# A change to a kernel

A Trainium2 kernel in raw Bass. Each change is traced through the code before it is run; then its result is given, and at the end why.

## The inputs

From the reference program:

~~~python
kernel_name = 'mk_seq_postln_d1_jaxref_r8_9f6494'
_drawn_inputs = setup_inputs
def setup_inputs(seed: int=0):
    np.random.seed(seed)
    _w = jnp.asarray
    def _L0_attn_setup():
        import jax, jax.numpy as jnp
        import numpy as np
        import math
        DIM = 128
        NUM_HEADS = 16
        HEAD_DIM = DIM // NUM_HEADS
        BATCH = 4
        SEQ = 512
        def _feature_map(x, R):
            x = x / math.sqrt(HEAD_DIM)
            proj = jnp.einsum('bhnd,dm->bhnm', x, R)
            sq_norm = jnp.sum(x * x, axis=-1, keepdims=True)
            return jnp.exp(proj - 0.5 * sq_norm)
        key = jax.random.key(seed)
        ks = jax.random.split(key, 10)
        s = 1.0 / math.sqrt(DIM)
        return {'x': jax.random.normal(ks[0], (BATCH, SEQ, DIM), dtype=jnp.float32), 'Wq': jax.random.normal(ks[1], (DIM, DIM), dtype=jnp.float32) * s, 'bq': jax.random.normal(ks[2], (DIM,), dtype=jnp.float32) * 0.01, 'Wk': jax.random.normal(ks[3], (DIM, DIM), dtype=jnp.float32) * s, 'bk': jax.random.normal(ks[4], (DIM,), dtype=jnp.float32) * 0.01, 'Wv': jax.random.normal(ks[5], (DIM, DIM), dtype=jnp.float32) * s, 'bv': jax.random.normal(ks[6], (DIM,), dtype=jnp.float32) * 0.01, 'Wo': jax.random.normal(ks[7], (DIM, DIM), dtype=jnp.float32) * s, 'bo': jax.random.normal(ks[8], (DIM,), dtype=jnp.float32) * 0.01, 'R': jax.random.normal(ks[9], (HEAD_DIM, HEAD_DIM), dtype=jnp.float32) * 0.4}
    _L0_attn_in = _L0_attn_setup()
    def _L0_ffn_setup():
        import jax, jax.numpy as jnp
        import numpy as np
        E, H, I, K = (8, 128, 256, 2)
        B, S = (4, 256)
        key = jax.random.key(seed)
        k1, k2, k3, k4 = jax.random.split(key, 4)
        x = jax.random.normal(k1, (B, S, H), dtype=jnp.float32)
        router_w = jax.random.uniform(k2, (E, H), dtype=jnp.float32, minval=-1.0, maxval=1.0) / np.sqrt(H).astype(np.float32)
        w13 = jax.random.normal(k3, (E, H, 2 * I), dtype=jnp.float32) * 0.02
        w2 = jax.random.normal(k4, (E, I, H), dtype=jnp.float32) * 0.02
        return {'x': x, 'router_w': router_w, 'w13': w13, 'w2': w2}
    _L0_ffn_in = _L0_ffn_setup()
    _d = {'L0_attn_x': _L0_attn_in['x'], 'L0_attn_Wq': _L0_attn_in['Wq'], 'L0_attn_bq': _L0_attn_in['bq'], 'L0_attn_Wk': _L0_attn_in['Wk'], 'L0_attn_bk': _L0_attn_in['bk'], 'L0_attn_Wv': _L0_attn_in['Wv'], 'L0_attn_bv': _L0_attn_in['bv'], 'L0_attn_Wo': _L0_attn_in['Wo'], 'L0_attn_bo': _L0_attn_in['bo'], 'L0_attn_R': _L0_attn_in['R'], 'L0_ffn_router_w': _L0_ffn_in['router_w'], 'L0_ffn_w13': _L0_ffn_in['w13'], 'L0_ffn_w2': _L0_ffn_in['w2']}
    _x0 = _d['L0_attn_x']
    _d['L0_attn_x'] = jax.random.normal(jax.random.fold_in(jax.random.key(seed), 1), (32, 256, 128), dtype=_x0.dtype)
    del _x0
    return _d
def setup_inputs(seed=0):
    import zlib
    import numpy as np
    out = dict(_drawn_inputs(seed))
    spreads = {}
    factors = {'L0_attn_bq': 8.0,
     'L0_attn_bk': 8.0,
     'L0_attn_bo': 8.0,
     'L0_ffn_router_w': 8.0,
     'L0_ffn_w13': 8.0,
     'L0_ffn_w2': 8.0}
    for name, (base, spread) in spreads.items():
        noise = np.random.default_rng([zlib.crc32(name.encode()), seed]).standard_normal(out[name].shape)
        drawn = base * np.exp(spread * noise) if base else spread * noise
        out[name] = jnp.asarray(drawn.astype(out[name].dtype))
    for name, factor in factors.items():
        out[name] = (out[name] * factor).astype(out[name].dtype)
    return out
~~~

## The kernel

This version passes the check below. Parts that the changes do not touch are left out, as marked.

~~~python
from contextlib import ExitStack
import numpy as np
import concourse.bass as bass
from concourse import mybir
ALU = mybir.AluOpType
ACT = mybir.ActivationFunctionType
F32 = mybir.dt.float32
F32R = mybir.dt.float32r
BF16 = mybir.dt.bfloat16
U32 = mybir.dt.uint32
I32 = mybir.dt.int32
AX_X = mybir.AxisListType.X
P = 128
DIM = 128
HEADS = 16
HEAD_DIM = DIM // HEADS
BATCHES, SEQ = 32, 256
TOKENS = BATCHES * SEQ
EXPERTS = 8
INNER = 256
TOP_K = 2
LN_EPS = 1e-5
GT = 4
GROUPS = TOKENS // (GT * P)
TILES = TOKENS // P
HALVES = 2
HALF_GROUPS = GROUPS // HALVES
CONSTANTS = 10
PAYLOAD = 4
ROW = DIM + PAYLOAD
CHOICES = TOP_K * TOKENS
HALF_CHOICES = CHOICES // HALVES
UNROLL = 12
BLOCKS = -(-(HALF_CHOICES // P + EXPERTS - 1) // UNROLL) * UNROLL
REGION = TOKENS // HALVES + P
HALF_ROWS = EXPERTS * REGION + UNROLL * P
FILLS = HALVES * (EXPERTS + UNROLL)
TURNS = HALVES * BLOCKS // UNROLL
LEAD = 4
Q, K, QR, KR = range(4)
HALF_PAIRS = HALF_GROUPS // 2
QUADS = HALF_GROUPS // 4
FIRST_PAIRS = TURNS // 2 + 1
def moe_kernel(nc, x, weights_fold, weights_rest, w13, w2, out):
    with ExitStack() as ctx:
        def sb(name, shape, dt=F32):
            return ctx.enter_context(nc.sbuf_tensor(name, shape, dt))
        def bank(name, shape, dt=F32):
            return ctx.enter_context(nc.psum_tensor(name, shape, dt))
        def sem(name):
            return ctx.enter_context(nc.semaphore(name))
        sorted_rows = nc.dram_tensor("sorted_rows", [HALVES * HALF_ROWS, ROW], F32, kind="Internal").ap()
        expert_out = nc.dram_tensor("expert_out", [CHOICES + FILLS * P, DIM], F32, kind="Internal").ap()
        fold_s = sb("fold_s", [P, 3 * DIM + 2])
        r_s, wq_s, wk_s = (fold_s[:, n * DIM:(n + 1) * DIM] for n in range(3))
        bq_s, bk_s = fold_s[:, 3 * DIM:3 * DIM + 1], fold_s[:, 3 * DIM + 1:3 * DIM + 2]
        rest_s = sb("rest_s", [P, 6 * DIM + EXPERTS])
        wvT_s, woT_s, bv_s, bo_s = (rest_s[:, n * DIM:(n + 1) * DIM] for n in range(2, 6))
        router_in = rest_s[:, 6 * DIM:6 * DIM + EXPERTS]
        router_s = sb("router_s", [P, EXPERTS])
# ... lines 61 to 67 left out
        blk_r = sb("blk_r", [P, P])
        proj_hi = sb("proj_hi", [P, 4, DIM], F32R)
        proj_lo = sb("proj_lo", [P, 4, DIM], F32R)
        bqr, bkr = sb("bqr", [P, 1]), sb("bkr", [P, 1])
        before = sb("before", [P, P], BF16)
        ones_b = sb("ones_b", [P, P], BF16)
        bo_split = sb("bo_split", [P, GT, DIM], BF16)
        bo_rest = sb("bo_rest", [P, 2, DIM])
# ... lines 76 to 150 left out
        def pair_in(b):
            return w13_s[:, 2 * b:2 * b + 2, :]
# ... lines 153 to 157 left out
        B = [bank(f"bank{n}", [P, 512]) for n in range(8)]
        fold_in, rest_in, xg_in = sem("fold_in"), sem("rest_in"), sem("xg_in")
# ... lines 160 to 168 left out
        c_pool, c_dve, c_pe, c_act = sem("c_pool"), sem("c_dve"), sem("c_pe"), sem("c_act")
# ... lines 170 to 186 left out
        def x_group(n):
            return x_all[:, n * GT:(n + 1) * GT, :].rearrange("p (h t) d -> p h t d", h=2)
        def live(g):
            return not isinstance(g, int) or 0 <= g < GROUPS
        def first(g):
            return isinstance(g, int) and g == 0
        def blocks_start(i):
            return isinstance(i, int) and i == GROUPS + 1
        def bc(ap, axis, shape):
            return ap.unsqueeze(axis).to_broadcast(shape)
        def constants_stand(eng):
            eng.wait_ge(c_dve, CONSTANTS)
        def known(eng, value):
            return value if isinstance(value, int) else eng.compute_val(value)
        def stage_a_turns(eng, turn):
            def straight(lo, hi, h):
                for i in range(lo, hi):
                    turn(i, h, i % 2)
            def pairs(lo, hi, h):
                with eng.Fori(lo, hi, 2) as i:
                    turn(i, h, lo % 2)
                    turn(i + 1, h, (lo + 1) % 2)
            straight(-1, 4, 0)
            pairs(4, HALF_GROUPS + 2, 0)
            straight(HALF_GROUPS + 2, HALF_GROUPS + 3, 0)
            pairs(HALF_GROUPS + 3, GROUPS - 1, 1)
            straight(GROUPS - 1, GROUPS + 3, 1)
        block = ctx.enter_context(nc.Block())
        @block.sync
        def _(sp):
            x_in_v = x_in[:, :, :].rearrange("p (h t) d -> p h t d", h=2)
            sp.dma_start(x_in_v, x_tok[0]).then_inc(xg_in, 16)
            sp.dma_start(fold_s[:, :], weights_fold).then_inc(fold_in, 16)
            sp.dma_start(rest_s[:, :], weights_rest).then_inc(rest_in, 16)
            sp.dma_start(w13_s[:, :, :], w13).then_inc(w13_in, 16)
            sp.wait_ge(pe_xT, 1)
# ... lines 223 to 230 left out
            def load_groups(lo, hi):
                with sp.Fori(lo, hi) as n:
                    group = x_tok[bass.ds(n, 1)].rearrange("n p h t d -> (n p) h t d")
                    constants_stand(sp)
                    sp.wait_ge(pe_xT, n)
                    sp.dma_start(x_in_v, group).then_inc(xg_in, 16)
            def fill(h):
                sp.wait_ge(fill_ready, h + 1)
                for s in scattered:
                    sp.wait_ge(s, (h + 1) * (16 * HALF_CHOICES // P // 2))
                starts = nc.values_load_multi_w_load_instructions(
                    fill_at[0:1, h, :], (mybir.EngineType.SP,), min_val=0, max_val=HALVES * HALF_ROWS - P,
                    skip_runtime_bounds_check_because="a region has a block's rows to spare")[1]
                for e in range(EXPERTS):
                    sp.dma_start(sorted_rows[bass.ds(starts[e], P), :], fill_rows[:, h * EXPERTS + e, :]
                                 ).then_inc(filled[h], 16)
# ... lines 247 to 256 left out
            def load_pair(b, g, again):
                if again is not None:
                    read = known(sp, again)
                    constants_stand(sp)
                    sp.wait_ge(f_add, read)
                src = pair[g] if isinstance(g, int) else \
                    pair[bass.ds(g, 1)].rearrange("n p h e -> (n p) h e")
                sp.dma_start(pair_in(b), src).then_inc(pair_loaded[b], 16)
# ... lines 265 to 304 left out
        def _(pool):
# ... lines 306 to 327 left out
            for h in range(HALVES):
                nc.gpsimd.iota(region_i[:, h, :], [[REGION, EXPERTS]], h * HALF_ROWS, 0)
                nc.gpsimd.iota(blk_row_i[:, h, :], [[P, BLOCKS]], h * HALF_ROWS, 0)
            nc.gpsimd.iota(blk_i[:, :], [[1, BLOCKS]], 0, 0).then_inc(c_pool, 1)
            nc.gpsimd.memset(fill_rows[:, :, :], 0.0).then_inc(c_pool, 1)
            pool.wait_ge(c_pool, 9)
            nc.gpsimd.tensor_copy(fill_rows[:, :, DIM:DIM + 1], fill_i[:, :].unsqueeze(2)).then_inc(fill_rows_ready, 1)
            def turn(i, h, par):
                c, d = i - 2, i - 3
                def scatter(t, k):
                    pool.indirect_dma_start(
                        out=sorted_rows[:, :],
                        out_offset=bass.IndirectOffsetOnAxis(
                            ap=slots[:, 1 - par, t, k:k + 1], axis=0),
                        in_=rows_now[:, 1 - par, t, :],
                        in_offset=None).then_inc(scattered[1 - par], 16)
                if live(c):
                    pool.wait_ge(dv_eps, c + 1)
                    nc.gpsimd.tensor_tensor(rstd[:, :], var_eps[:, :], minus_half[:, :], ALU.pow).then_inc(pl_rstd, 1)
                if live(d):
                    ready = known(pool, d + 1)
                    constants_stand(pool)
                    pool.wait_ge(dv_slot, ready)
                    pool.wait_ge(dv_pay, ready)
                    for t in range(GT):
                        scatter(t, 0)
                        scatter(t, 1)
            pool.wait_ge(c_dve, CONSTANTS)
            stage_a_turns(pool, turn)
            def inverse_std(b, g, again):
                if again is not None:
                    pool.wait_ge(f_fin, again)
                pool.wait_ge(f_eps, g + 1)
                nc.gpsimd.tensor_tensor(rstd2[:, b, :], var_eps2[:, b, :], minus_half[:, :],
                                        ALU.pow).then_inc(f_rstd, 1)
# ... lines 363 to 379 left out
            with pool.Fori(1, HALF_PAIRS) as m:
                store_turn(m + FIRST_PAIRS, m)
            store_turn(TURNS - 1)
            pool.wait_ge(f_fin, HALF_GROUPS)
            with pool.Fori(QUADS, 2 * QUADS) as q:
                for b in range(4):
                    inverse_std(b, 4 * q + b, 4 * q + b - 3)
        @block.scalar
        def _(act):
            act.wait_ge(rest_in, 16)
            nc.scalar.activation(proj_hi[:, Q:K + 1, :], rest_s[:, 0:2 * DIM].rearrange("p (n d) -> p n d", n=2),
                                 ACT.Copy).then_inc(c_act, 1)
            nc.scalar.activation(router_s[:, :], router_in, ACT.Copy, scale=2.0).then_inc(c_act, 1)
            act.wait_ge(c_pe, 2)
            nc.scalar.activation(proj_hi[:, QR, :], B[0][:, 0:P], ACT.Copy).then_inc(c_act, 1)
            nc.scalar.activation(proj_hi[:, KR, :], B[1][:, 0:P], ACT.Copy).then_inc(c_act, 1)
            nc.scalar.activation(bqr[:, :], B[0][:, P:P + 1], ACT.Copy).then_inc(c_act, 1)
            nc.scalar.activation(bkr[:, :], B[1][:, P:P + 1], ACT.Copy).then_inc(c_act, 1)
            act.wait_ge(c_act, 6)
            def round_weights(experts):
                for e in experts:
                    nc.scalar.activation(w13_hi[:, e, :], w13_s[:, e, :], ACT.Copy, scale=2.0).then_inc(w13_h, 1)
            def round_x(j, u):
                act.wait_ge(d_xT, j + 1)
                nc.scalar.activation(blk_xT_hi[:, u % 2, :], B[4 + u % 2][:, 0:P], ACT.Copy).then_inc(d_xTh, 1)
            def turn(i, h, par):
                n, a, b, c = i + 1, i, i - 1, i - 2
                if live(a):
                    act.wait_ge(pe_q, a + 1)
                    nc.scalar.activation(q_sq[:, :], B[1][:, :], ACT.Square, bias=bq_s[:, :]).then_inc(ac_sq, 1)
                if live(b):
                    act.wait_ge(pe_kT, b + 1)
                    nc.scalar.activation(k_tok[:, :, :], B[3][:, :].rearrange("p (t d) -> p t d", t=GT),
                                         ACT.Copy).then_inc(ac_kT, 1)
                if live(a):
                    act.wait_ge(ac_sq, 2 * a + 1)
                    nc.scalar.activation(q_sq_hi[:, :], q_sq[:, :], ACT.Copy).then_inc(ac_q2, 1)
                    act.wait_ge(pe_k, a + 1)
                    nc.scalar.activation(k_sq[:, :], B[2][:, :], ACT.Square, bias=bk_s[:, :]).then_inc(ac_sq, 1)
                    act.wait_ge(ac_sq, 2 * a + 2)
                    nc.scalar.activation(k_sq_hi[:, :], k_sq[:, :], ACT.Copy).then_inc(ac_k2, 1)
                if blocks_start(i):
                    round_x(0, 0)
                    round_x(1, 1)
                if live(c):
                    act.wait_ge(dv_shift, c + 1)
                    if not (isinstance(c, int) and c < 2):
                        act.wait_ge(scattered[par], (c - par) * (8 * TOP_K * GT))
                    for t in range(GT):
                        st = nc.scalar.activation(rows_now[:, par, t, 0:DIM], resid[:, t, :], ACT.Identity,
                                                  bias=shift[:, t:t + 1], scale=rstd[:, t:t + 1])
                    st.then_inc(ac_rows, 1)
                if live(a):
                    act.wait_ge(pe_fq, a + 1)
                    if not first(a):
                        act.wait_ge(pe_att, a)
                    nc.scalar.activation(q_feat[:, :], B[1][:, :], ACT.Exp, bias=bqr[:, :]).then_inc(ac_fq, 1)
                if live(n):
                    act.wait_ge(pe_xT, n + 1)
                    nc.scalar.activation(xT_hi[:, 1 - par, :], B[0][:, :], ACT.Copy)
                    nc.scalar.activation(xT[:, 1 - par, :], B[0][:, :], ACT.Copy).then_inc(ac_xT, 1)
                if live(c):
                    act.wait_ge(pe_x2T, c + 1)
                    nc.scalar.activation(x2T[:, :, :], B[6][:, :].rearrange("p (t d) -> p t d", t=GT),
                                         ACT.Copy).then_inc(ac_x2T, 1)
                if live(a):
                    act.wait_ge(pe_fk, a + 1)
                    nc.scalar.activation(k_feat[:, :], B[2][:, :], ACT.Exp, bias=bkr[:, :]).then_inc(ac_fk, 1)
                if live(b):
                    act.wait_ge(pe_attT, b + 1)
                    nc.scalar.activation(attnT[:, :, :], B[4][:, :].rearrange("p (t d) -> p t d", t=GT),
                                         ACT.Copy).then_inc(ac_attT, 1)
                if live(c):
                    act.wait_ge(dv_gap, c + 1)
                    nc.scalar.activation(exp8[:, :, :], gap8[:, :, :], ACT.Exp).then_inc(ac_exp8, 1)
                if isinstance(i, int) and 0 <= i < 4:
                    act.wait_ge(w13_in, 16)
                    round_weights(range(i * EXPERTS // 4, (i + 1) * EXPERTS // 4))
            stage_a_turns(act, turn)
            def silu(j, u):
                act.wait_ge(d_h, j + 1)
                nc.scalar.activation(silu_g[:, u % 2, :], B[u % 2][:, 0:INNER], ACT.Silu).then_inc(d_silu, 1)
            def hidden_out(j, u):
                act.wait_ge(d_hT, j + 1)
                nc.scalar.activation(hiddenT[:, u % 2, :], B[2 + u % 2][:, 0:INNER], ACT.Copy).then_inc(d_hTc, 1)
            out_v = out.rearrange("(n h) (p t) d -> n p h t d", n=GROUPS, h=2, t=2)
            def finish_tile(b, g, t):
                if t == 0:
# ... lines 468 to 478 left out
            def expert_turn(i, start, end, m=None, late=None):
                for u in range(UNROLL):
                    j = i * UNROLL + u
                    silu(j, u)
                    if not (end and u >= UNROLL - 2):
                        round_x(j + 2, u)
                    if not (start and u == 0):
                        hidden_out(j - 1, (u - 1) % 2)
                    if m is not None and u >= 8:
                        finish_tile(0, 2 * m, u - 8)
                    if late is not None and 3 <= u < 7:
                        finish_tile(1, late, u - 3)
# ... lines 491 to 503 left out
        def _(dve):
            dve.wait_ge(c_pool, 8)
            hm = head_mask[:, :, :].rearrange("p h d -> p (h d)")
            nc.vector.tensor_scalar(neg_half_sum[:, :], hm, -0.5 / HEAD_DIM, None, ALU.mult).then_inc(c_dve, 1)
            nc.vector.tensor_copy(iota_e[:, :], iota_ei[:, :]).then_inc(c_dve, 1)
            nc.vector.tensor_copy(tok2_f[:, :], tok2_i[:, :]).then_inc(c_dve, 1)
            nc.vector.tensor_copy(region_f[:, :, :], region_i[:, :, :]).then_inc(c_dve, 1)
            nc.vector.tensor_copy(blk_f[:, :], blk_i[:, :]).then_inc(c_dve, 1)
            nc.vector.tensor_copy(blk_row_f[:, :, :], blk_row_i[:, :, :]).then_inc(c_dve, 1)
            nc.vector.tensor_copy(place[:, 0, GT, :], region_i[:, 0, :]).then_inc(c_dve, 1)
            nc.vector.tensor_copy(place[:, HALF_GROUPS + 1, GT, :], region_i[:, 1, :]).then_inc(c_dve, 1)
            nc.vector.tensor_copy(kv_den[:, 0, DIM:DIM + HEADS], head_mask[:, :, 0]).then_inc(c_dve, 1)
            nc.vector.tensor_copy(kv_den[:, 1, DIM:DIM + HEADS], head_mask[:, :, 0]).then_inc(c_dve, 1)
            dve.wait_ge(fold_in, 16)
            nc.vector.scalar_tensor_tensor(blk_r[:, :], r_s[:, :], float(HEAD_DIM) ** -0.5, hm,
                                           ALU.mult, ALU.mult).then_inc(c_dve, 1)
            dve.wait_ge(rest_in, 16)
            nc.vector.tensor_copy(bo_split[0:1, :, :], bc(bo_s[0:1, :], 1, [1, GT, DIM])).then_inc(c_dve, 1)
            dve.wait_ge(c_dve, 12)
            nc.vector.tensor_tensor(bo_rest[0:1, 0, :], bo_s[0:1, :], bo_split[0:1, 0, :],
                                    ALU.subtract).then_inc(c_dve, 1)
            dve.wait_ge(c_dve, 13)
            nc.vector.tensor_copy(bo_split[32:33, :, :], bc(bo_rest[0:1, 0, :], 1, [1, GT, DIM])).then_inc(c_dve, 1)
            dve.wait_ge(c_dve, 14)
            nc.vector.tensor_copy(bo_rest[32:33, 0, :], bo_rest[0:1, 0, :]).then_inc(c_dve, 1)
            dve.wait_ge(c_dve, 15)
            nc.vector.tensor_tensor(bo_rest[32:33, 1, :], bo_rest[32:33, 0, :], bo_split[32:33, 0, :],
                                    ALU.subtract).then_inc(c_dve, 1)
            dve.wait_ge(c_dve, 16)
            nc.vector.tensor_copy(bo_split[64:65, :, :], bc(bo_rest[32:33, 1, :], 1, [1, GT, DIM])).then_inc(c_dve, 1)
            dve.wait_ge(c_act, 1)
            nc.vector.tensor_tensor(proj_lo[:, Q:K + 1, :], rest_s[:, 0:2 * DIM].rearrange("p (n d) -> p n d", n=2),
                                    proj_hi[:, Q:K + 1, :].bitcast(F32), ALU.subtract).then_inc(c_dve, 1)
            dve.wait_ge(c_act, 6)
            nc.vector.tensor_tensor(proj_lo[:, QR, :], B[0][:, 0:P], proj_hi[:, QR, :].bitcast(F32),
                                    ALU.subtract).then_inc(c_dve, 1)
            nc.vector.tensor_tensor(proj_lo[:, KR, :], B[1][:, 0:P], proj_hi[:, KR, :].bitcast(F32),
                                    ALU.subtract).then_inc(c_dve, 1)
            def xT_copy(j, u):
                dve.wait_ge(d_xTh, j + 1)
                nc.vector.tensor_tensor(blk_xT_lo[:, u % 2, :], B[4 + u % 2][:, 0:P],
                                        blk_xT_hi[:, u % 2, :].bitcast(F32), ALU.subtract).then_inc(d_xTc, 1)
            def turn(i, h, par):
                n, a, b, c, d = i + 1, i, i - 1, i - 2, i - 3
                if live(c):
                    dve.wait_ge(pe_wo, c + 1)
                    if isinstance(c, int) and c < 3:
                        dve.wait_ge(x_in_a, 16 * 3)
                    else:
                        dve.wait_ge(x_in_b, 16 * (GROUPS - 3))
                    nc.vector.tensor_tensor(resid[:, :, :], B[5][:, :].rearrange("p (t d) -> p t d", t=GT),
                                            x_all[:, bass.ds(c * GT, GT), :], ALU.add).then_inc(dv_res, 1)
# ... lines 556 to 570 left out
                if live(a):
                    dve.wait_ge(ac_q2, a + 1)
                    nc.vector.tensor_tensor(q_sq_lo[:, :], q_sq[:, :], q_sq_hi[:, :].bitcast(F32),
                                            ALU.subtract).then_inc(dv_q2, 1)
                if live(d):
                    dve.wait_ge(pe_place, d + 1)
# ... lines 577 to 646 left out
                if live(c):
# ... lines 648 to 657 left out
                    nc.vector.tensor_tensor(gap8[:, :, :], top8[:, :, :], top8[:, :, 0:1].to_broadcast([P, GT, 8]),
                                            ALU.subtract).then_inc(dv_gap, 1)
                    dve.wait_ge(dv_idx, c + 1)
                    nc.vector.tensor_tensor(
# ... lines 662 to 668 left out
                if isinstance(i, int) and 0 <= i < 4:
                    for e in range(i * EXPERTS // 4, (i + 1) * EXPERTS // 4):
                        dve.wait_ge(w13_h, e + 1)
                        nc.vector.scalar_tensor_tensor(w13_lo[:, e, :], w13_s[:, e, :], 2.0,
                                                       w13_hi[:, e, :].bitcast(F32),
                                                       ALU.mult, ALU.subtract).then_inc(w13_l, 1)
            def table_counts(h):
                n = 9 * h
                ends = place[:, (h + 1) * (HALF_GROUPS + 1) - 1, GT, :]
                nc.vector.tensor_copy(fill_at[:, h, :], ends).then_inc(fill_ready, 1)
                nc.vector.tensor_tensor(count_f[:, :], ends, region_f[:, h, :], ALU.subtract).then_inc(tb, 1)
                dve.wait_ge(tb, n + 1)
                nc.vector.tensor_scalar(count_i[:, :], count_f[:, :], float(P - 1), None, ALU.add).then_inc(tb, 1)
# ... lines 682 to 699 left out
                                        ALU.mult).then_inc(tb, 1)
                mine = slice(h * BLOCKS, (h + 1) * BLOCKS)
                nc.vector.tensor_reduce(blk_expert[:, mine], past[:, :, :], AX_X, ALU.add)
                dve.wait_ge(tb, n + 8)
                nc.vector.tensor_reduce(blk_skip[:, :], past_skip[:, :, :], AX_X, ALU.add).then_inc(tb, 1)
                dve.wait_ge(tb, n + 9)
                nc.vector.tensor_scalar(blk_expert_i[:, LEAD + h * BLOCKS:LEAD + (h + 1) * BLOCKS], blk_expert[:, mine], float(EXPERTS - 1), None, ALU.min)
                nc.vector.tensor_tensor(blk_row[:, mine], blk_skip[:, :], blk_row_f[:, h, :],
                                        ALU.add).then_inc(table_ready, 1)
            stage_a_turns(dve, turn)
            def gate_up(j, u):
                dve.wait_ge(d_silu, j + 1)
                nc.vector.tensor_tensor(hidden[:, u % 2, :], silu_g[:, u % 2, :], B[u % 2][:, INNER:2 * INNER],
                                        ALU.mult).then_inc(d_mul, 1)
            def weigh(j, u, again):
                dve.wait_ge(d_y, j + 1)
                if again is not None:
                    dve.wait_ge(blk_stored[u], again)
                nc.vector.scalar_tensor_tensor(blk_out[:, u, :], B[6 + u % 2][:, 0:DIM], blk_w[:, u:u + 1],
                                               blk_in[:, u, 0:DIM], ALU.mult, ALU.add).then_inc(d_yw, 1)
            def payload(i, part, start):
# ... lines 721 to 733 left out
                nc.vector.tensor_tensor(blk_w[:, s], w_diff[:, s], blk_in[:, s, DIM + 2],
                                        ALU.add).then_inc(d_pay, 1)
            def pair_sum(b, g, loads, half):
                if half == 0:
                    dve.wait_ge(pair_loaded[b], 16 * loads)
                pr = pair_in(b)[:, half, :].rearrange("p (t k d) -> p t k d", t=2, k=TOP_K)
                st = nc.vector.tensor_tensor(x_all[:, bass.ds(g * GT + 2 * half, 2), :],
                                             pr[:, :, 0, :], pr[:, :, 1, :], ALU.add)
                if half == 1:
                    st.then_inc(f_add, 1)
            def pair_stats(b, g, half):
                if half == 0:
                    added = known(dve, g + 1)
                    constants_stand(dve)
                    dve.wait_ge(f_add, added)
                mine = x_all[:, bass.ds(g * GT + 2 * half, 2), :]
                for t in range(2):
                    st = nc.vector.bn_stats(stats2[:, b, 2 * half + t, :], mine[:, t, :])
                if half == 1:
                    st.then_inc(f_stat, 1)
            def pair_var(b, g):
                measured = known(dve, g + 1)
                constants_stand(dve)
                dve.wait_ge(f_stat, measured)
                for t in range(GT):
                    st = nc.vector.bn_aggr(meanvar2[:, b, t, :], stats2[:, b, t, :])
                st.then_inc(f_mv, 1)
                dve.wait_ge(f_mv, g + 1)
                nc.vector.tensor_scalar(var_eps2[:, b, :], meanvar2[:, b, :, 1], LN_EPS, None,
                                        ALU.add).then_inc(f_eps, 1)
            def pair_shift(b, g):
                dve.wait_ge(f_rstd, g + 1)
                nc.vector.scalar_tensor_tensor(shift2[:, b, :], meanvar2[:, b, :, 0], -1.0, rstd2[:, b, :],
                                               ALU.mult, ALU.mult).then_inc(f_shift, 1)
            def expert_turn(i, start, end, m=None, late=None):
                for u in range(UNROLL):
                    j = i * UNROLL + u
                    gate_up(j, u)
                    if not (end and u >= UNROLL - 2):
                        xT_copy(j + 2, u)
                    if not (start and u < 2):
                        su = (u - 2) % UNROLL
                        again = None if (start or (u < 2 and isinstance(i, int) and i == 1)) else \
                            (16 * i if u >= 2 else 16 * (i - 1))
                        if su == 0:
                            dve.wait_ge(d_pay, 2 * i + 1)
                        elif su == UNROLL // 2:
                            dve.wait_ge(d_pay, 2 * i + 2)
                        weigh(j - 2, su, again)
                    if u == 1:
                        payload(i, 0, start)
                    if u == 1 + UNROLL // 2:
                        payload(i, 1, start)
                    if u == 3 and isinstance(i, int) and i == 1:
                        table_counts(1)
                    if u == 5 and isinstance(i, int) and i == 1:
                        table_blocks(1)
                    if m is not None:
                        g = 2 * m
                        if u in (0, 2):
                            pair_sum(0, g, m + 1, u // 2)
                        if u in (3, 4):
                            pair_stats(0, g, u - 3)
                        if u == 5:
                            pair_var(0, g)
                        if u in (6, 8):
                            pair_sum(1, g + 1, m + 1, u // 2 - 3)
                        if u in (9, 10):
                            pair_stats(1, g + 1, u - 9)
                        if u == 11:
                            pair_var(1, g + 1)
                        if u == 7:
                            pair_shift(0, g)
                    if late is not None and u == 2:
                        pair_shift(1, late)
            expert_turn(0, True, False)
            expert_turn(1, False, False)
            with dve.Fori(2, FIRST_PAIRS) as i:
                expert_turn(i, False, False)
            expert_turn(FIRST_PAIRS, False, False, 0)
            with dve.Fori(1, HALF_PAIRS) as m:
                expert_turn(m + FIRST_PAIRS, False, False, m, 2 * m - 1)
            expert_turn(TURNS - 1, False, True, None, HALF_GROUPS - 1)
            weigh(TURNS * UNROLL - 2, UNROLL - 2, 16 * (TURNS - 1))
            weigh(TURNS * UNROLL - 1, UNROLL - 1, 16 * (TURNS - 1))
            def quad_turn(q, start):
                for b in range(4):
                    g = 4 * q + b
                    for half in range(2):
                        pair_sum(b, g, HALF_PAIRS + q - QUADS + 1 if b < 2 else q - QUADS + 1, half)
                    for half in range(2):
                        pair_stats(b, g, half)
                    if not (start and b == 0):
                        pair_shift((b - 1) % 4, g - 1)
                    pair_var(b, g)
            quad_turn(QUADS, True)
            with dve.Fori(QUADS + 1, 2 * QUADS) as q:
                quad_turn(q, False)
            pair_shift(3, GROUPS - 1)
        @block.tensor
        def _(pe):
            pe.wait_ge(c_dve, 11)
            nc.tensor.matmul(B[0][:, 0:P], wq_s[:, :], blk_r[:, :], start=True, stop=True)
            nc.tensor.matmul(B[0][:, P:P + 1], blk_r[:, :], bq_s[:, :], start=True, stop=True).then_inc(c_pe, 1)
            nc.tensor.matmul(B[1][:, 0:P], wk_s[:, :], blk_r[:, :], start=True, stop=True)
            nc.tensor.matmul(B[1][:, P:P + 1], blk_r[:, :], bk_s[:, :], start=True, stop=True).then_inc(c_pe, 1)
            pe.wait_ge(c_act, 6)
            pe.wait_ge(c_dve, 20)
            def project(bank, par, which, stop=True):
                parts = [(proj_hi, xT_hi), (proj_lo, xT_hi), (proj_hi, xT_lo)]
                for p, (weights, moving) in enumerate(parts):
                    mm = nc.tensor.matmul(B[bank][:, :], weights[:, which, :], moving[:, par, :],
                                          start=(p == 0), stop=(stop and p == 2))
                return mm
            def experts_of(lo, count):
                return nc.values_load_multi_w_load_instructions(
                    blk_expert_i[0:1, bass.ds(lo + LEAD, count)], (mybir.EngineType.PE,),
                    min_val=0, max_val=EXPERTS - 1,
                    skip_runtime_bounds_check_because="the table holds a count of experts, at most the last")[1]
            def xT_blk(i, u, start):
                j = i * UNROLL + u
                pe.wait_ge(blk_loaded[u], 16 * (i + 1))
                if not start:
                    pe.wait_ge(d_xTc, j - 1)
                nc.tensor.transpose(B[4 + u % 2][:, 0:P], blk_in[:, u, 0:DIM], ident[:, :]).then_inc(d_xT, 1)
            def up(j, u, e, start):
                pe.wait_ge(d_xTc, j + 1)
                if not start:
                    pe.wait_ge(d_mul, j - 1)
                parts = [(blk_xT_hi, w13_hi), (blk_xT_hi, w13_lo), (blk_xT_lo, w13_hi)]
                for n, (rows, weights) in enumerate(parts):
                    mm = nc.tensor.matmul(B[u % 2][:, :], rows[:, u % 2, :],
                                          weights[:, bass.ds(e, 1), :].rearrange("p a i -> p (a i)"),
                                          start=(n == 0), stop=(n == 2))
                mm.then_inc(d_h, 1)
            first_experts = []
            def turn(i, h, par):
# ... lines 871 to 934 left out
                if blocks_start(i):
                    pe.wait_ge(dv_res, GROUPS)
                    xT_blk(0, 0, True)
                    xT_blk(0, 1, True)
# ... lines 939 to 950 left out
                if live(a):
# ... lines 952 to 954 left out
                    nc.tensor.matmul(B[2][:, :], neg_half_sum[:, :], k_sq_hi[:, :], start=False, stop=False)
                    nc.tensor.matmul(B[2][:, :], neg_half_sum[:, :], k_sq_lo[:, :], start=False, stop=True).then_inc(pe_fk, 1)
                if live(b):
                    pe.wait_ge(dv_att, b + 1)
# ... lines 959 to 962 left out
                    pe.wait_ge(ac_x2T, c + 1)
                    if not first(c):
                        pe.wait_ge(dv_both, c)
                    for t in range(GT):
                        mm = nc.tensor.matmul(B[7][:, t * EXPERTS:(t + 1) * EXPERTS], x2T[:, t, :], router_s[:, :],
                                              start=True, stop=True)
                    mm.then_inc(pe_logit, 1)
                if live(b):
                    pe.wait_ge(ac_attT, b + 1)
                    nc.tensor.matmul(B[5][:, :], ones_b[:, :], bo_split[:, :, :].rearrange("p t d -> p (t d)"),
                                     start=True, stop=False)
                    for t in range(GT):
                        mm = nc.tensor.matmul(B[5][:, t * P:(t + 1) * P], attnT[:, t, :], woT_s[:, :],
                                              start=False, stop=(t == GT - 1))
                    mm.then_inc(pe_wo, 1)
            stage_a_turns(pe, turn)
            def hidT(j, u, start):
                pe.wait_ge(d_mul, j + 1)
                if not start:
                    pe.wait_ge(d_hTc, j - 1)
                for c in range(2):
                    mm = nc.tensor.transpose(B[2 + u % 2][:, c * P:(c + 1) * P], hidden[:, u % 2, c * P:(c + 1) * P],
                                             ident[:, :])
                mm.then_inc(d_hT, 1)
            def down(j, u, e, start):
                pe.wait_ge(d_hTc, j + 1)
                if not start:
                    pe.wait_ge(d_yw, j - 1)
                for c in range(2):
                    mm = nc.tensor.matmul(B[6 + u % 2][:, 0:DIM], hiddenT[:, u % 2, c * P:(c + 1) * P],
                                          w2_s[:, bass.ds(e, 1), c, :].rearrange("p a d -> p (a d)"),
                                          start=(c == 0), stop=(c == 1))
                mm.then_inc(d_y, 1)
            def expert_turn(i, start, end):
                if start:
                    es = dict(zip(range(UNROLL), first_experts))
                else:
                    es = dict(zip(range(-LEAD, UNROLL), experts_of(i * UNROLL - LEAD, LEAD + UNROLL)))
                for u in range(UNROLL):
                    j = i * UNROLL + u
                    if not (start and u < 2):
                        up(j, u, es[u], False)
                    if u < UNROLL - 2:
                        xT_blk(i, u + 2, False)
                    elif not end:
                        xT_blk(i + 1, u + 2 - UNROLL, False)
                    if not (start and u == 0):
                        hidT(j - 1, u + 1, start and u < 3)
                    if not (start and u < 2):
                        down(j - 2, u, es[u - 2], start and u < 4)
# ... lines 1013 to 1025 left out
def kernel(**inputs):
# ... lines 1027 to 1047 left out
    for name, a in laid.items():
        a = _np.ascontiguousarray(a)
        arrays[f"in_{name}"] = a
        args.append(nc.dram_tensor(f"in_{name}", a.shape, _mybir.dt.from_np(a.dtype), kind="ExternalInput").ap())
    args.append(nc.dram_tensor("out_0", (BATCHES, SEQ, DIM), _mybir.dt.float32, kind="ExternalOutput").ap())
# ... lines 1053 to 1056 left out
~~~

## The check

Each version is built for the chip and then run in the instruction-level simulator with its race detector on. The run must end, and the outputs must be finite and agree with the reference within bounds. A version can fail by a data race, a semaphore race, a deadlock, NaN or inf, wrong values, a read of memory that it has not written, or a refusal by the build. The simulator fills memory that was never written with NaN and refuses most reads of bytes that still belong to an earlier tile.

## Change 1, to the kernel above

~~~diff
--- before.py
+++ after.py
@@ -206,7 +206,7 @@
                 with eng.Fori(lo, hi, 2) as i:
                     turn(i, h, lo % 2)
                     turn(i + 1, h, (lo + 1) % 2)
-            straight(-1, 4, 0)
+            straight(0, 4, 0)
             pairs(4, HALF_GROUPS + 2, 0)
             straight(HALF_GROUPS + 2, HALF_GROUPS + 3, 0)
             pairs(HALF_GROUPS + 3, GROUPS - 1, 1)
@@ -386,16 +386,6 @@
                     inverse_std(b, 4 * q + b, 4 * q + b - 3)
         @block.scalar
         def _(act):
-            act.wait_ge(rest_in, 16)
-            nc.scalar.activation(proj_hi[:, Q:K + 1, :], rest_s[:, 0:2 * DIM].rearrange("p (n d) -> p n d", n=2),
-                                 ACT.Copy).then_inc(c_act, 1)
-            nc.scalar.activation(router_s[:, :], router_in, ACT.Copy, scale=2.0).then_inc(c_act, 1)
-            act.wait_ge(c_pe, 2)
-            nc.scalar.activation(proj_hi[:, QR, :], B[0][:, 0:P], ACT.Copy).then_inc(c_act, 1)
-            nc.scalar.activation(proj_hi[:, KR, :], B[1][:, 0:P], ACT.Copy).then_inc(c_act, 1)
-            nc.scalar.activation(bqr[:, :], B[0][:, P:P + 1], ACT.Copy).then_inc(c_act, 1)
-            nc.scalar.activation(bkr[:, :], B[1][:, P:P + 1], ACT.Copy).then_inc(c_act, 1)
-            act.wait_ge(c_act, 6)
             def round_weights(experts):
                 for e in experts:
                     nc.scalar.activation(w13_hi[:, e, :], w13_s[:, e, :], ACT.Copy, scale=2.0).then_inc(w13_h, 1)
@@ -455,6 +445,17 @@
                 if isinstance(i, int) and 0 <= i < 4:
                     act.wait_ge(w13_in, 16)
                     round_weights(range(i * EXPERTS // 4, (i + 1) * EXPERTS // 4))
+            turn(-1, 0, 1)
+            act.wait_ge(rest_in, 16)
+            nc.scalar.activation(proj_hi[:, Q:K + 1, :], rest_s[:, 0:2 * DIM].rearrange("p (n d) -> p n d", n=2),
+                                 ACT.Copy).then_inc(c_act, 1)
+            nc.scalar.activation(router_s[:, :], router_in, ACT.Copy, scale=2.0).then_inc(c_act, 1)
+            act.wait_ge(c_pe, 2)
+            nc.scalar.activation(proj_hi[:, QR, :], B[4][:, 0:P], ACT.Copy).then_inc(c_act, 1)
+            nc.scalar.activation(proj_hi[:, KR, :], B[5][:, 0:P], ACT.Copy).then_inc(c_act, 1)
+            nc.scalar.activation(bqr[:, :], B[4][:, P:P + 1], ACT.Copy).then_inc(c_act, 1)
+            nc.scalar.activation(bkr[:, :], B[5][:, P:P + 1], ACT.Copy).then_inc(c_act, 1)
+            act.wait_ge(c_act, 6)
             stage_a_turns(act, turn)
             def silu(j, u):
                 act.wait_ge(d_h, j + 1)
@@ -517,28 +518,6 @@
             dve.wait_ge(fold_in, 16)
             nc.vector.scalar_tensor_tensor(blk_r[:, :], r_s[:, :], float(HEAD_DIM) ** -0.5, hm,
                                            ALU.mult, ALU.mult).then_inc(c_dve, 1)
-            dve.wait_ge(rest_in, 16)
-            nc.vector.tensor_copy(bo_split[0:1, :, :], bc(bo_s[0:1, :], 1, [1, GT, DIM])).then_inc(c_dve, 1)
-            dve.wait_ge(c_dve, 12)
-            nc.vector.tensor_tensor(bo_rest[0:1, 0, :], bo_s[0:1, :], bo_split[0:1, 0, :],
-                                    ALU.subtract).then_inc(c_dve, 1)
-            dve.wait_ge(c_dve, 13)
-            nc.vector.tensor_copy(bo_split[32:33, :, :], bc(bo_rest[0:1, 0, :], 1, [1, GT, DIM])).then_inc(c_dve, 1)
-            dve.wait_ge(c_dve, 14)
-            nc.vector.tensor_copy(bo_rest[32:33, 0, :], bo_rest[0:1, 0, :]).then_inc(c_dve, 1)
-            dve.wait_ge(c_dve, 15)
-            nc.vector.tensor_tensor(bo_rest[32:33, 1, :], bo_rest[32:33, 0, :], bo_split[32:33, 0, :],
-                                    ALU.subtract).then_inc(c_dve, 1)
-            dve.wait_ge(c_dve, 16)
-            nc.vector.tensor_copy(bo_split[64:65, :, :], bc(bo_rest[32:33, 1, :], 1, [1, GT, DIM])).then_inc(c_dve, 1)
-            dve.wait_ge(c_act, 1)
-            nc.vector.tensor_tensor(proj_lo[:, Q:K + 1, :], rest_s[:, 0:2 * DIM].rearrange("p (n d) -> p n d", n=2),
-                                    proj_hi[:, Q:K + 1, :].bitcast(F32), ALU.subtract).then_inc(c_dve, 1)
-            dve.wait_ge(c_act, 6)
-            nc.vector.tensor_tensor(proj_lo[:, QR, :], B[0][:, 0:P], proj_hi[:, QR, :].bitcast(F32),
-                                    ALU.subtract).then_inc(c_dve, 1)
-            nc.vector.tensor_tensor(proj_lo[:, KR, :], B[1][:, 0:P], proj_hi[:, KR, :].bitcast(F32),
-                                    ALU.subtract).then_inc(c_dve, 1)
             def xT_copy(j, u):
                 dve.wait_ge(d_xTh, j + 1)
                 nc.vector.tensor_tensor(blk_xT_lo[:, u % 2, :], B[4 + u % 2][:, 0:P],
@@ -706,6 +685,28 @@
                 nc.vector.tensor_scalar(blk_expert_i[:, LEAD + h * BLOCKS:LEAD + (h + 1) * BLOCKS], blk_expert[:, mine], float(EXPERTS - 1), None, ALU.min)
                 nc.vector.tensor_tensor(blk_row[:, mine], blk_skip[:, :], blk_row_f[:, h, :],
                                         ALU.add).then_inc(table_ready, 1)
+            turn(-1, 0, 1)
+            dve.wait_ge(c_act, 1)
+            nc.vector.tensor_tensor(proj_lo[:, Q:K + 1, :], rest_s[:, 0:2 * DIM].rearrange("p (n d) -> p n d", n=2),
+                                    proj_hi[:, Q:K + 1, :].bitcast(F32), ALU.subtract).then_inc(c_dve, 1)
+            dve.wait_ge(c_act, 6)
+            nc.vector.tensor_tensor(proj_lo[:, QR, :], B[4][:, 0:P], proj_hi[:, QR, :].bitcast(F32),
+                                    ALU.subtract).then_inc(c_dve, 1)
+            nc.vector.tensor_tensor(proj_lo[:, KR, :], B[5][:, 0:P], proj_hi[:, KR, :].bitcast(F32),
+                                    ALU.subtract).then_inc(c_dve, 1)
+            nc.vector.tensor_copy(bo_split[0:1, :, :], bc(bo_s[0:1, :], 1, [1, GT, DIM])).then_inc(c_dve, 1)
+            dve.wait_ge(c_dve, 15)
+            nc.vector.tensor_tensor(bo_rest[0:1, 0, :], bo_s[0:1, :], bo_split[0:1, 0, :],
+                                    ALU.subtract).then_inc(c_dve, 1)
+            dve.wait_ge(c_dve, 16)
+            nc.vector.tensor_copy(bo_split[32:33, :, :], bc(bo_rest[0:1, 0, :], 1, [1, GT, DIM])).then_inc(c_dve, 1)
+            dve.wait_ge(c_dve, 17)
+            nc.vector.tensor_copy(bo_rest[32:33, 0, :], bo_rest[0:1, 0, :]).then_inc(c_dve, 1)
+            dve.wait_ge(c_dve, 18)
+            nc.vector.tensor_tensor(bo_rest[32:33, 1, :], bo_rest[32:33, 0, :], bo_split[32:33, 0, :],
+                                    ALU.subtract).then_inc(c_dve, 1)
+            dve.wait_ge(c_dve, 19)
+            nc.vector.tensor_copy(bo_split[64:65, :, :], bc(bo_rest[32:33, 1, :], 1, [1, GT, DIM])).then_inc(c_dve, 1)
             stage_a_turns(dve, turn)
             def gate_up(j, u):
                 dve.wait_ge(d_silu, j + 1)
@@ -816,29 +817,22 @@
             expert_turn(TURNS - 1, False, True, None, HALF_GROUPS - 1)
             weigh(TURNS * UNROLL - 2, UNROLL - 2, 16 * (TURNS - 1))
             weigh(TURNS * UNROLL - 1, UNROLL - 1, 16 * (TURNS - 1))
-            def quad_turn(q, start):
-                for b in range(4):
-                    g = 4 * q + b
-                    for half in range(2):
-                        pair_sum(b, g, HALF_PAIRS + q - QUADS + 1 if b < 2 else q - QUADS + 1, half)
-                    for half in range(2):
-                        pair_stats(b, g, half)
-                    if not (start and b == 0):
-                        pair_shift((b - 1) % 4, g - 1)
-                    pair_var(b, g)
-            quad_turn(QUADS, True)
-            with dve.Fori(QUADS + 1, 2 * QUADS) as q:
-                quad_turn(q, False)
+            def sum_of(g):
+                b, q = g % 4, g // 4
+                for half in range(2):
+                    pair_sum(b, g, HALF_PAIRS + q - QUADS + 1 if b < 2 else q - QUADS + 1, half)
+            sum_of(HALF_GROUPS)
+            for g in range(HALF_GROUPS, GROUPS):
+                for half in range(2):
+                    pair_stats(g % 4, g, half)
+                if g + 1 < GROUPS:
+                    sum_of(g + 1)
+                if g > HALF_GROUPS:
+                    pair_shift((g - 1) % 4, g - 1)
+                pair_var(g % 4, g)
             pair_shift(3, GROUPS - 1)
         @block.tensor
         def _(pe):
-            pe.wait_ge(c_dve, 11)
-            nc.tensor.matmul(B[0][:, 0:P], wq_s[:, :], blk_r[:, :], start=True, stop=True)
-            nc.tensor.matmul(B[0][:, P:P + 1], blk_r[:, :], bq_s[:, :], start=True, stop=True).then_inc(c_pe, 1)
-            nc.tensor.matmul(B[1][:, 0:P], wk_s[:, :], blk_r[:, :], start=True, stop=True)
-            nc.tensor.matmul(B[1][:, P:P + 1], blk_r[:, :], bk_s[:, :], start=True, stop=True).then_inc(c_pe, 1)
-            pe.wait_ge(c_act, 6)
-            pe.wait_ge(c_dve, 20)
             def project(bank, par, which, stop=True):
                 parts = [(proj_hi, xT_hi), (proj_lo, xT_hi), (proj_hi, xT_lo)]
                 for p, (weights, moving) in enumerate(parts):
@@ -969,12 +963,23 @@
                     mm.then_inc(pe_logit, 1)
                 if live(b):
                     pe.wait_ge(ac_attT, b + 1)
+                    if first(b):
+                        pe.wait_ge(c_dve, 20)
                     nc.tensor.matmul(B[5][:, :], ones_b[:, :], bo_split[:, :, :].rearrange("p t d -> p (t d)"),
                                      start=True, stop=False)
                     for t in range(GT):
                         mm = nc.tensor.matmul(B[5][:, t * P:(t + 1) * P], attnT[:, t, :], woT_s[:, :],
                                               start=False, stop=(t == GT - 1))
                     mm.then_inc(pe_wo, 1)
+            pe.wait_ge(c_pool, 4)
+            turn(-1, 0, 1)
+            pe.wait_ge(c_dve, 11)
+            nc.tensor.matmul(B[4][:, 0:P], wq_s[:, :], blk_r[:, :], start=True, stop=True)
+            nc.tensor.matmul(B[4][:, P:P + 1], blk_r[:, :], bq_s[:, :], start=True, stop=True).then_inc(c_pe, 1)
+            nc.tensor.matmul(B[5][:, 0:P], wk_s[:, :], blk_r[:, :], start=True, stop=True)
+            nc.tensor.matmul(B[5][:, P:P + 1], blk_r[:, :], bk_s[:, :], start=True, stop=True).then_inc(c_pe, 1)
+            pe.wait_ge(c_act, 6)
+            pe.wait_ge(c_dve, 14)
             stage_a_turns(pe, turn)
             def hidT(j, u, start):
                 pe.wait_ge(d_mul, j + 1)
~~~

### Trace

1. The hunks, in diff order.
 - `stage_a_turns`: `straight(-1, 4, 0)` becomes `straight(0, 4, 0)` for all four callers (pool, act, dve, pe).
 - Act: the weight-rounding prologue (`proj_hi`, `router_s`, `bqr`, `bkr`, sem `c_act`) moves behind a new `turn(-1, 0, 1)`. Its PSUM reads move from B[0]/B[1] to B[4]/B[5].
 - DVE: the `bo_split`/`bo_rest` chain and the `proj_lo` ops move behind `turn(-1, 0, 1)`, `proj_lo` first. `wait_ge(rest_in, 16)` disappears and the `c_dve` values are renumbered.
 - DVE tail: `quad_turn` and its Fori are replaced by an unrolled loop that sums group g+1 between the statistics and the variance of group g.
 - PE: the prologue matmuls move behind `wait_ge(c_pool, 4)` and `turn(-1, 0, 1)`, and write B[4]/B[5]. The wait for `c_dve` 20 becomes 14, with `if first(b): pe.wait_ge(c_dve, 20)` before the `bo_split` matmul.

2. Turn -1. The old call was `turn(-1, 0, -1 % 2)`, and Python gives -1 % 2 = 1, so the new arguments (-1, 0, 1) match. Pool makes no such call: its turn -1 has c = -3 and d = -4, both failing `0 <= g < GROUPS`, so it issued nothing. Each engine still runs -1, 0, 1, 2, 3, then the pairs from 4.

3. Could turn -1 need the weights not yet computed? On Act only n = 0 is live: `wait_ge(pe_xT, 1)`, then B[0] is copied to `xT_hi[:, 0]` and `xT[:, 0]`, incrementing `ac_xT`. No weight is read. The n parts of the DVE and PE turns lie in left-out lines. Printed Act code waits `pe_q`, `pe_k` at a + 1 under `live(a)`, which fits projections belonging to turn a, but the PE lines themselves are unseen and no fault is inferred from them.

4. Start-up cycle? PE: `c_pool` 4, turn -1, `c_dve` 11, four matmuls, `c_act` 6, `c_dve` 14. DVE: ten constants, `blk_r` (the 11th), turn -1, `c_act` 1. Act: turn -1 on `pe_xT` 1, `rest_in`, two activations, `c_pe` 2, four more. SP issues the first x load and both weight loads before `wait_ge(pe_xT, 1)`. The 11th `c_dve` increment precedes the DVE's turn -1, so PE is not held by it. The chain runs x load, PE transpose, Act copy, then weights, and no printed wait points backwards.

5. Does `c_pool` 4 cover the identity that the transpose reads? Previously `c_dve` 11 implied `c_pool` 8. The increments from 1 to 7 are in left-out lines; `blk_i` is the 8th and `fill_rows` the 9th, consistent with the DVE's wait for 8 and pool's for 9. Which one carries `ident` cannot be read. All come from one engine, so 4 names a definite prefix. Coverage remains an unseen fact.

6. `c_dve` numbering. After 11: `proj_lo[Q:K+1]` 12, QR 13, KR 14, `bo_split[0:1]` 15. Wait 15, `bo_rest[0:1, 0]` 16; wait 16, `bo_split[32:33]` 17; wait 17, `bo_rest[32:33, 0]` 18; wait 18, `bo_rest[32:33, 1]` 19; wait 19, `bo_split[64:65]` 20. Every same-engine read-after-write has its semaphore wait, which the Trainium skill's Vector engine page requires since its DRAIN is no visibility fence. PE's 14 covers exactly the three `proj_lo` writes.

7. Who orders `bo_split` before its matmul? b = 0 occurs in turn 1, a Python integer from `straight(0, 4, 0)`, so `first(b)` is true and `wait_ge(c_dve, 20)` is emitted before the matmul. Later b follow on the same queue. DVE reaches 20 before its turn 0 and needs nothing from PE after `c_act` 6, so the wait ends.

8. The removed `rest_in` wait on DVE: its first read of `rest_s` now follows `wait_ge(c_act, 1)`, and Act's first increment follows `act.wait_ge(rest_in, 16)`. The `bo_s` reads come later still. The DMA is ordered transitively. `fold_in` is still waited for before `blk_r`, which also gives PE `wq_s`, `wk_s`, `bq_s` and `bk_s` through `c_dve` 11.

9. PSUM banks. The Trainium skill's PSUM page says that two engines on one bank and quadrant at once collide, reads included. PE finishes both B[4] and B[5] before Act reads (`c_pe` 2, the increment on the last matmul of each pair). Act finishes all four reads before DVE reads (`c_act` 6). PE proceeds only after `c_act` 6 and `c_dve` 14. The next printed users, `attT` in B[4] and `pe_wo` in B[5], come in later turns. B[0], now holding the group 0 transpose, is untouched by the fold, so Act's copy of it cannot meet those matmuls. The second `start=True` in each bank clears bits, not data, and nothing accumulates onto columns 0:P afterwards; B[5] is later restarted across all 512 columns.

10. Operands: B[4][:, 0:P] has 128 fp32 columns and column P is one more, inside a 512-column bank. DVE takes one PSUM input with one SBUF input. `bo_rest`/`bo_split` pairs begin at the same partition, 0 or 32, so no cross-quadrant pair appears.

11. DVE tail numbers: GROUPS = 16, HALF_GROUPS = 8, QUADS = 2, HALF_PAIRS = 4. sum_of(8): b = 0, q = 2, loads 5. g = 10: b = 2, loads 1. g = 12: b = 0, q = 3, loads 6. g = 15: b = 3, loads 2. These equal the old expression.

12. Can the early sum wait for a load that waits for the DVE? sum_of(12) runs in the trip g = 11. Apart from the constants, `load_pair` waits only `f_add`; buffer 0 was last read by sum 8, which brings `f_add` to 9, while `f_add` stands at 12 there. For the last, sum_of(15) needs buffer 3 free after sum 11, `f_add` 12, and `f_add` stands at 15. The caller's exact `again` is left out, but the preceding group's sum is already issued whenever the next is awaited. None of the load's printed waits names a statistic, shift or finish.

13. Same-slot hazards. stats(g) waits `f_add` g + 1, reached by sum g. var(g) waits `f_stat` g + 1. Trip 8: stats 8, sum 9, var 8, no shift (shift 7 was done by `late`). Trip 12: stats 12, sum 13, shift 11, var 12. Trip 15: stats 15, shift 14, var 15, then shift 15. `var_eps2[:, b]` is rewritten at var(g) after shift(g-4) waited `f_rstd` g - 3, so pool's read is finished.

14. `shift2[:, b]` against Act's reading of group g - 4: pool's `inverse_std` waits `f_fin` g - 3 before raising `f_rstd` to g + 1, and `pair_shift` waits for that. Sum g + 1 writes x_all slice g + 1 only, away from group g's finish. Pool's wait for `f_eps` g + 1 meets var(g), which does not depend on that finish, so the loop does not lock.

15. Weighing: counts, bank handovers and the unrolled tail all close on printed waits. The riskiest new access is PE's turn -1 reading `ident` under `pe.wait_ge(c_pool, 4)`, the line meant to order it, whose producers are left out. The riskiest printed one, the `bo_split` matmul, closes on `pe.wait_ge(c_dve, 20)`. The forecast is a pass.

Verdict before the run: it passes the check (chance of passing: 86 in 100).

### Result

The version passed the check.

## Why change 1 passed

A near version failed with a data race:

~~~text
RaceCondition: Single-core race (core 0)
READ(bo_rest) without proper synchronization with prior op WRITE(bo_rest) which is DVE instruction #17, but this READ is only synchronized with DVE instructions through #16.
Prior Instruction I-3068 : DVE TensorTensor out=[dt.float32@bo_rest_set:[[256, 1], [1, 128]]] in=[dt.float32@rest_s_set+640:[[776, 1], [1, 128]], dt.bfloat16@bo_split_set:[[512, 1], [1, 128]]] op=AluOpType.subtract  update:S[c_dve]+=4
Current Instruction I-3070 : DVE TensorCopy out=[dt.bfloat16@bo_split_set+16384:[[512, 1], [1, 512]]] in=[dt.float32@bo_rest_set:[[256, 1], [0, 4], [1, 128]]]  update:S[c_dve]+=4
~~~

From that version to this one:

~~~diff
--- before.py
+++ after.py
@@ -695,17 +695,17 @@
             nc.vector.tensor_tensor(proj_lo[:, KR, :], B[5][:, 0:P], proj_hi[:, KR, :].bitcast(F32),
                                     ALU.subtract).then_inc(c_dve, 1)
-            nc.vector.tensor_copy(bo_split[0:1, :, :], bc(bo_s[0:1, :], 1, [1, GT, DIM])).then_inc(c_dve, 4)
+            nc.vector.tensor_copy(bo_split[0:1, :, :], bc(bo_s[0:1, :], 1, [1, GT, DIM])).then_inc(c_dve, 1)
             dve.wait_ge(c_dve, 15)
             nc.vector.tensor_tensor(bo_rest[0:1, 0, :], bo_s[0:1, :], bo_split[0:1, 0, :],
-                                    ALU.subtract).then_inc(c_dve, 4)
+                                    ALU.subtract).then_inc(c_dve, 1)
             dve.wait_ge(c_dve, 16)
-            nc.vector.tensor_copy(bo_split[32:33, :, :], bc(bo_rest[0:1, 0, :], 1, [1, GT, DIM])).then_inc(c_dve, 4)
+            nc.vector.tensor_copy(bo_split[32:33, :, :], bc(bo_rest[0:1, 0, :], 1, [1, GT, DIM])).then_inc(c_dve, 1)
             dve.wait_ge(c_dve, 17)
-            nc.vector.tensor_copy(bo_rest[32:33, 0, :], bo_rest[0:1, 0, :]).then_inc(c_dve, 4)
+            nc.vector.tensor_copy(bo_rest[32:33, 0, :], bo_rest[0:1, 0, :]).then_inc(c_dve, 1)
             dve.wait_ge(c_dve, 18)
             nc.vector.tensor_tensor(bo_rest[32:33, 1, :], bo_rest[32:33, 0, :], bo_split[32:33, 0, :],
-                                    ALU.subtract).then_inc(c_dve, 4)
+                                    ALU.subtract).then_inc(c_dve, 1)
             dve.wait_ge(c_dve, 19)
-            nc.vector.tensor_copy(bo_split[64:65, :, :], bc(bo_rest[32:33, 1, :], 1, [1, GT, DIM])).then_inc(c_dve, 4)
+            nc.vector.tensor_copy(bo_split[64:65, :, :], bc(bo_rest[32:33, 1, :], 1, [1, GT, DIM])).then_inc(c_dve, 1)
             stage_a_turns(dve, turn)
             def gate_up(j, u):
~~~

The easiest place to break was the moved `bo_split`/`bo_rest` chain, where each DVE op after the first reads what an earlier DVE op wrote. The Trainium skill's Vector engine page says the DRAIN does not make such a read safe, so each wait value must be reachable only once the producer has finished.

In the passing version the count is 14 after `proj_lo[:, KR, :]`. The first `bo_split` copy makes it 15 and the `bo_rest[0:1, 0, :]` subtraction makes it 16. `dve.wait_ge(c_dve, 16)` therefore cannot pass before the subtraction completes. The remaining chain ops give 17, 18, 19 and 20.

The near version kept those waits but used `.then_inc(c_dve, 4)`. The first copy then gives 18, and the subtraction 22. The wait for 16 is already met at 18, so the copy into `bo_split[32:33]` can read `bo_rest` before it is written. The message names exactly this pair: I-3068 writes `bo_rest`, I-3070 reads it, both with `c_dve+=4`, and the read is synchronized only through #16, not #17. The deciding rule is semaphore arithmetic in the code; the need for a wait is from the skill page and the message. The near version on a chip: not run.

The trace in hindsight. The forecast was right. Step 6 decided it: it counted 12 to 20 one increment at a time and matched every wait to its producer, which is what the near version broke. Step 7 correctly placed the wait for 20 before the `bo_split` matmul. Three steps are loose, without effect on the forecast. Step 2 says that each engine still runs turn -1, but Pool no longer does, and that turn issued nothing there. Steps 13 and 14 name group g - 4 as the last user of a slot, which holds only from g = 12: the first half used slots 0 and 1 alone, so groups 8 and 9 follow groups 6 and 7, whose shifts are issued before the tail and whose finishes Pool awaits with `pool.wait_ge(f_fin, HALF_GROUPS)`. Step 5 left `ident` under `c_pool` 4 open because its producer is left out; the simulator pass settles that for the checker. Step 3 rested on unseen DVE and PE lines of turn -1, step 9 partly on unseen PE users of B[4], step 12 on the unseen caller of `load_pair`, and step 14 on the unseen body of `finish_tile`; no race or deadlock was reported for any of them.

To carry over. When a chain of same-engine DVE ops counted on one semaphore is moved or renumbered, recompute the count after each increment, size included, and check that each wait value is unreachable until the op that wrote the operand has incremented.
